# A change to a kernel

A Trainium2 kernel in raw Bass. Each change is traced through the code before it is run; then its result is given, and at the end why.

## The inputs

The reference program's inputs, by name, type and shape:

~~~text
x: float32 [64, 32, 256]
ctx_1024: float32 [64, 257, 256]
L0_xattn_Wq: float32 [256, 256]
L0_xattn_bq: float32 [256]
L0_xattn_Wk: float32 [256, 256]
L0_xattn_bk: float32 [256]
L0_xattn_Wv: float32 [256, 256]
L0_xattn_bv: float32 [256]
L0_xattn_Wo: float32 [256, 256]
L0_xattn_bo: float32 [256]
L0_attn_Wqkv: float32 [256, 768]
L0_attn_bqkv: float32 [768]
L0_attn_Wout: float32 [256, 256]
L0_attn_bout: float32 [256]
L0_attn_Wgate: float32 [256, 256]
L0_attn_bgate: float32 [256]
L0_attn_pos_bias: float32 [40, 16]
L0_ffn_w_gate: float32 [768, 256]
L0_ffn_w_up: float32 [768, 256]
L0_ffn_w_down: float32 [256, 768]
L1_xattn_Wq: float32 [256, 256]
L1_xattn_bq: float32 [256]
L1_xattn_Wk: float32 [256, 256]
L1_xattn_bk: float32 [256]
L1_xattn_Wv: float32 [256, 256]
L1_xattn_bv: float32 [256]
L1_xattn_Wo: float32 [256, 256]
L1_xattn_bo: float32 [256]
L1_attn_Wqkv: float32 [256, 768]
L1_attn_bqkv: float32 [768]
L1_attn_W1p: float32 [256, 64]
L1_attn_W2p: float32 [256, 64]
L1_attn_plucker_scale: float32 [16]
L1_attn_Wout: float32 [256, 256]
L1_attn_bout: float32 [256]
L1_ffn_w1_w: float32 [1024, 256]
L1_ffn_w1_s: float32 [1024]
L1_ffn_w2_w: float32 [1024, 256]
L1_ffn_w2_s: float32 [1024]
L1_ffn_h1_w: float32 [1024, 1024]
L1_ffn_h1_s: float32 [1024]
L1_ffn_h2_w: float32 [1024, 1024]
L1_ffn_h2_s: float32 [1024]
L1_ffn_w3_w: float32 [256, 1024]
L1_ffn_w3_s: float32 [256]
~~~

## The kernel

This version passes the check below. Parts that the changes do not touch are left out, as marked.

~~~python
import concourse.bass as bass
from concourse import mybir
from contextlib import ExitStack
F32, I16, U16 = mybir.dt.float32, mybir.dt.int16, mybir.dt.uint16
ALU = mybir.AluOpType
ACT = mybir.ActivationFunctionType
AX = mybir.AxisListType
P = 128
D = 256
KI = D // P
NSEQ = 64
L = 32
S = 257
T = NSEQ * L // P
SPT = P // L
H = 16
HD = D // H
G = 4
J = H // G
NL = 4
NT = T // NL
F0 = 768
# ... lines 23 to 25 left out
BLK = 512
NB = NSEQ * L // BLK
TPB = BLK // P
EPS = 1e-5
MAGIC = 12582912.0
QMAX = 32767.0
NLINE = 6
SLOT = 32
def perceiver(nc, A, out):
    ctx = ExitStack()
    with ctx:
        def sb(name, shape, dt=F32):
            return ctx.enter_context(nc.sbuf_tensor(name, shape, dt))
        def sem(name):
            return ctx.enter_context(nc.semaphore(name))
        def lanes(name):
            return [sem(f"{name}{l}") for l in range(NL)]
# ... lines 43 to 45 left out
        mask_hr = sb("mask_hr", [P, 4])
# ... lines 47 to 50 left out
        minus_half = sb("minus_half", [P, H])
# ... lines 52 to 68 left out
        LANE = 5888
        R1 = NL * LANE
        W0 = 2 * F0 // P * NSEQ * L
        RSIZE = W0 + 2 * 4608 + T * D + 1536
        R = sb("R", [P, RSIZE])
# ... lines 74 to 86 left out
        def put(at, sizes):
            places = []
            for s in sizes:
                places.append(at)
                at += s
            return places
        lane_at = [put(l * LANE, [256, 256, 2048, 512, 1024, 512, 256, 256, 256, 512]) for l in range(NL)]
        xn = [view(a[0], D) for a in lane_at]
# ... lines 95 to 98 left out
        kbd = [view(a[2], 2048) for a in lane_at]
        om = [view(a[2], D) for a in lane_at]
        kT = [view(a[3], D) for a in lane_at]
# ... lines 102 to 112 left out
        mv = [sb(f"mv{l}", [P, 2]) for l in range(NL)]
        vare = [sb(f"vare{l}", [P, 1]) for l in range(NL)]
        rstd = [sb(f"rstd{l}", [P, 1]) for l in range(NL)]
# ... lines 116 to 127 left out
        XN = a[6] + 512
        WT = XN + T * D
# ... lines 130 to 139 left out
        f_stats = sb("f_stats", [P, T, 6])
        f_mv = sb("f_mv", [P, T, 2])
        f_ve = sb("f_ve", [P, T])
        f_rstd = sb("f_rstd", [P, T])
        f_nmr = sb("f_nmr", [P, T])
        wmax = sb("wmax", [P, 3, 48, 1])
        wsc = sb("wsc", [P, 3, 48, 1])
        winv = sb("winv", [P, 3, 48, 1])
        W_PART = [P, 48 // NT, 32]
        f_stats4 = f_stats.rearrange("p (i l) c -> p i l c", l=NL)
        amax = sb("amax", [P, 2 * NF0, NB, 1])
        pmax = sb("pmax", [P, 5])
        allmax = sb("allmax", [P, 5])
        qsc = sb("qsc", [P, 5])
        qinv = sb("qinv", [P, 5])
        qus = sb("qus", [P, 1])
        xmax = sb("xmax", [P, 2])
        QX, QG, QU, QS, QO = range(5)
        a = put(NF0 * NSEQ * L, [256, 256, 512] + [KI * S] * 6 + [512] * 4 + [G * S] * 2 + [1024, 64, 256, 128, 128])
# ... lines 159 to 186 left out
        magic = sb("magic", [P, 1])
        ps = ctx.enter_context(nc.psum_tensor("ps", [P, 8, 512], F32))
        in_const, in_later_const = sem("in_const"), sem("in_later_const")
        in_x = sem("in_x")
        in_w = {k: sem(f"in_w_{k}") for k in ("x0", "a0", "nat", "x1", "a1", "ffn", "ffn2")}
        posmask_ready, gate_bias_ready, pl_scale_ready, consts_made = map(
            sem, ("posmask_ready", "gate_bias_ready", "pl_scale_ready", "consts_made"))
        ctxk_in = lanes("ctxk_in")
        names = ("stats_ready mv_ready vare_ready rstd_ready xn_ready xnT_ready xnT_copied x_biased "
                 "qk_ready v_ready k_masked qT_copied v_copied v_turned v_spread scores_ready scores_masked max_ready scores_shifted "
                 "probs_ready sum_ready pT_ready pT_copied o_ready o_normed oT_ready oT_copied oT_gated "
                 "gate_tanh y_ready x_updated "
                 "lines_in lines_mul lines_step lines_sq lines_sum q_slots k_slots "
                 "qk_slots_ready q_evac kT_copied").split()
        s = {n: sem(n) for n in names}
        def tile(n, l):
            return NL * n + l + 1
        dve_link = sem("dve_link")
        passed = {e: sem(f"{e}_passed") for e in ("act", "dve", "pool", "pe")}
        def after(eng, m, value):
            if not (isinstance(value, int) and value <= 0):
                eng.wait_ge(m, value)
        def stand(eng, e):
            eng.sem_inc(passed[e], 1)
        links = {}
        def link(eng, chain, ins):
            links[chain] = links.get(chain, 0) + 1
            ins.then_inc(chain, 1)
            eng.wait_ge(chain, links[chain])
        w_max, w_scale, w_inverse, w_divided, w_rounded = map(
            sem, ("w_max", "w_scale", "w_inverse", "w_divided", "w_rounded"))
        wT_quant, wT_turned, wT_copied = sem("wT_quant"), sem("wT_turned"), sem("wT_copied")
        f0_stats, f0_mv, f0_ve, f0_rstd, f0_pmax, f0_allmax, f0_scale = map(
            sem, ("f0_stats", "f0_mv", "f0_ve", "f0_rstd", "f0_pmax", "f0_allmax", "f0_scale"))
        f0_xn, f0_xna, f0_xmax, f0_xT, f0_xr, f0_xq, f0_ug, f0_ugc, f0_ugm = map(
            sem, ("f0_xn", "f0_xna", "f0_xmax", "f0_xT", "f0_xr", "f0_xq", "f0_ug", "f0_ugc", "f0_ugm"))
        f0_gi, f0_sg, f0_si, f0_sd, f0_g2, f0_ui, f0_gj, f0_o = map(
            sem, ("f0_gi", "f0_sg", "f0_si", "f0_sd", "f0_g2", "f0_ui", "f0_gj", "f0_o"))
        f0_or, f0_oq, f0_y, f0_x = map(sem, ("f0_or", "f0_oq", "f0_y", "f0_x"))
        c_last_in, c_vl_ps, c_vl_done, c_kl_done = map(sem, ("c_last_in", "c_vl_ps", "c_vl_done", "c_kl_done"))
# ... lines 227 to 237 left out
        def f0_part(k):
            gate, k = k < NF0 * NB, k % (NF0 * NB)
            return gate, k // NF0, k % NF0
        RING1, RING2, RING3 = (4, 5, 0, 1), (2, 3, 4, 5), (0, 1)
        block = ctx.enter_context(nc.Block())
        X0, A0, A1 = "x0", "a0", "a1"
        SLOTS0, SLOTS1 = 20, 28
        def run_lanes(eng, slots, stages):
            lag = slots // NL
            def a_round(i, steps, i_behind, steps_behind):
                for slot in range(slots):
                    for l in sorted(range(NL), key=lambda l: -((slot - lag * l) % slots)):
                        of_round, n = (steps_behind, i_behind) if slot < lag * l else (steps, i)
                        for at, step in of_round:
                            if at == (slot - lag * l) % slots:
                                step(l, n)
            behind = ()
            for enter, steps in stages:
                enter()
                a_round(0, steps, NT - 1, behind)
                with eng.Fori(1, NT) as i:
                    a_round(i, steps, i - 1, steps)
                behind = steps
            a_round(NT, (), NT - 1, behind)
        BASE = {X0: 0, A0: NT, A1: 2 * NT}
        NORM = {X0: 0, A0: NT, A1: 3 * NT}
        N1 = 2 * T
        WOUT = {X0: x0_wo, A0: a0_wout, A1: a1_wout}
        BOUT = {X0: BO0, A0: BOA, A1: BOB}
        BIAS_Q = {X0: BQ0, A0: BQA}
        BIAS_K = {X0: BK0, A0: BKA}
        BIAS_V = {X0: colb[:, BV0, :], A0: colb[:, BVA, :], A1: a1_bv[:, :]}
        N_CONST, N_LATER_CONST = 7, 6
        xl = x[:, :, :].rearrange("p (i l) d -> p i l d", l=NL)
        bank = [[ps[:, 2 * l + i, :] for i in range(2)] for l in range(NL)]
        def halves(ap):
            return ap.rearrange("p (a b) -> p a b", b=P)
# ... lines 275 to 282 left out
            def load_ctxk(l, i):
                sp.dma_start(ctxk[l], A["ctxk"][:, NL * i + l]).then_inc(ctxk_in[l], 16)
# ... lines 285 to 300 left out
                    sp.wait_ge(s["v_ready"], tile(i - 1, l))
# ... lines 302 to 325 left out
        def _(pe):
# ... lines 327 to 330 left out
            def project(dst, w, src, fo):
                for ki in range(KI):
                    r = mm(dst, w[:, ki, fo * P:(fo + 1) * P], src[:, ki, :], start=(ki == 0), stop=(ki == KI - 1))
                return r
            def project_rows(dst, src, w):
                for ki in range(KI):
                    r = mm(dst, src[:, ki, :], w[:, ki], start=(ki == 0), stop=(ki == KI - 1))
                return r
            def p_turn(kind, l, n):
                pe.wait_ge(s["xn_ready"], tile(n, l))
                for ki in range(KI):
                    r = tr(halves(bank[l][0])[:, ki, :], xn[l][:, ki * P:(ki + 1) * P], ident[:])
                r.then_inc(s["xnT_ready"], 1)
            def p_project(kind, l, n):
# ... lines 345 to 363 left out
                for fo in range(KI):
                    r = project(qk[:, KI + fo, :], wk, src, fo)
                r.then_inc(s["qk_ready"], 1)
                if kind == A0:
                    for fo in range(KI):
                        project(vb[:, KI + fo, :], a0_wg, xnT[l], fo)
                for fo in range(KI):
                    r = project(vb[:, fo, :], wv, src, fo)
                r.then_inc(s["v_ready"], 1)
            def p_slots(kind, l, n):
                pe.wait_ge(s["q_slots"], tile(n - BASE[A1], l))
                for g in range(G):
                    r = tr(bank[l][0][:, g * P:(g + 1) * P], qs[l][:, J * g:J * (g + 1), :], ident[:])
                pe.wait_ge(s["k_slots"], tile(n - BASE[A1], l))
                pe.wait_ge(s["v_copied"], tile(n, l))
                for g in range(G):
                    r = tr(bank[l][1][:, g * P:(g + 1) * P], ks[l][:, J * g:J * (g + 1), :], ident[:])
                r.then_inc(s["qk_slots_ready"], 1)
            def p_scores(kind, l, n):
                pe.wait_ge(s["k_masked"], tile(n, l))
                pe.wait_ge(s["qT_copied"], tile(n, l))
                if kind == A1:
                    sh = bank[l][0].rearrange("p (a c w r k) -> p a w r c k", a=KI, c=2, w=2, k=L)
                    for g in range(G):
                        for b in range(SPT):
                            r = mm(sh[b * L:(b + 1) * L, g // 2, g % 2],
                                   qT1[l][:, g * P + b * L:g * P + (b + 1) * L],
                                   kbd[l][:, (g * SPT + b) * P:(g * SPT + b + 1) * P], start=True, stop=True)
                else:
                    pe.wait_ge(s["v_copied"], tile(n, l))
                    if kind == A0:
                        pe.wait_ge(s["gate_tanh"], tile(n - BASE[A0], l))
                    stand(pe, "pe")
                    for ki in range(KI):
                        for b in range(SPT):
                            for w in range(2):
                                rows = slice(w * (P // 2), (w + 1) * (P // 2))
                                r = mm(bank[l][w][b * L:(b + 1) * L, ki * P:(ki + 1) * P],
                                       qT[l][rows, ki * P + b * L:ki * P + (b + 1) * L],
                                       kbd[l][rows, (ki * SPT + b) * P:(ki * SPT + b + 1) * P], start=True, stop=True)
                r.then_inc(s["scores_ready"], 1)
            def p_turn_probs(kind, l, n):
                pe.wait_ge(s["probs_ready"], tile(n, l))
                for g in range(G):
                    r = tr(bank[l][1][:, g * P:(g + 1) * P], pr[l][:, J * g:J * (g + 1), :], ident[:])
                r.then_inc(s["pT_ready"], 1)
            def p_values(kind, l, n):
                pe.wait_ge(s["v_spread"], tile(n, l))
                pe.wait_ge(s["pT_copied"], tile(n, l))
                o = bank[l][0][:, 0:D].rearrange("p (a r c e) -> p a c r e", a=KI, c=2, e=HD)
                for ki in range(KI):
                    for hh in range(2):
                        for b in range(SPT):
                            r = mm(o[b * L:(b + 1) * L, ki, hh], pT[l][:, 2 * ki + hh, b * L:(b + 1) * L],
                                   vbd[l][:, (ki * SPT + b) * 2 + hh, :].rearrange("p (r e) -> p r e", e=HD),
                                   start=True, stop=True)
                r.then_inc(s["o_ready"], 1)
            def p_turn_out(kind, l, n):
                pe.wait_ge(s["o_normed"], tile(n, l))
                for half in range(KI):
                    r = tr(bank[l][0][:, D + half * P:D + (half + 1) * P], om[l][:, half * P:(half + 1) * P], ident[:])
                r.then_inc(s["oT_ready"], 1)
            def p_out(kind, l, n):
                if kind == A0:
                    pe.wait_ge(s["oT_gated"], tile(n - BASE[A0], l))
                else:
                    pe.wait_ge(s["oT_copied"], tile(n if kind == X0 else n - NT, l))
                project_rows(bank[l][1][:, 0:D], oT[l], WOUT[kind]).then_inc(s["y_ready"], 1)
            pe.wait_ge(in_const, 16 * N_CONST)
            WEIGHTS = {"x0": 4, "a0": 3, "a1": 4}
            def attention(kind, w, steps):
                return (lambda: pe.wait_ge(in_w[w], 16 * WEIGHTS[w]),
                        [(at, lambda l, i, step=step: step(kind, l, i + (NORM if step is p_turn else BASE)[kind]))
                         for at, step in steps])
            steps_0 = [(2, p_turn), (4, p_project), (8, p_scores), (11, p_turn_probs), (13, p_values), (15, p_turn_out),
                       (17, p_out)]
            run_lanes(pe, SLOTS0, [attention(X0, "x0", steps_0), attention(A0, "a0", steps_0)])
            for l in range(NL):
                pe.wait_ge(s["x_updated"], tile(2 * NT - 1, l))
            k = 0
            for m in F0_WEIGHTS:
                pe.wait_ge(wT_quant, 3 * NT)
                w = w_nat[m].rearrange("p a b -> p (a b)")
                a_n, b_n = (NF0, KI) if m < 2 else (KI, NF0)
                for bi in range(b_n):
                    for ai in range(a_n):
# ... lines 450 to 458 left out
            for b in range(NB):
                pe.wait_ge(f0_xn if b < NB // 2 else f0_xna, TPB * (b % (NB // 2) + 1))
                for ki in range(KI):
                    for t in range(TPB):
# ... lines 463 to 473 left out
            def f0_down(b):
                pe.wait_ge(f0_oq, NF0 * (b + 1))
                for t in range(TPB):
                    if b:
                        pe.wait_ge(f0_x, 1 + TPB * (b - 1) + t + 1)
                    for f in range(NF0):
                        r = mm(ps[:, t, 0:D], oq[b % 2][:, f, t * P:(t + 1) * P], wdT[:, f, :],
                               start=(f == 0), stop=(f == NF0 - 1))
                    r.then_inc(f0_y, 1)
            yb, ob = ps[:, 7, 0:D], ps[:, 7, D:D + P]
            def c_turn(t):
                pe.wait_ge(s["xn_ready"], N1 + t + 1)
                for ki in range(KI):
                    r = tr(yb[:, ki * P:(ki + 1) * P], c_xn[:, ki * P:(ki + 1) * P], ident[:])
                r.then_inc(s["xnT_ready"], 1)
            def c_query(t):
                pe.wait_ge(s["xnT_copied"], N1 + t + 1)
                for fo in range(KI):
                    r = project(yb[:, fo * P:(fo + 1) * P], x1_wq, c_xnT, fo)
                r.then_inc(n_q, 1)
            def c_keys(u):
                for fo in range(KI):
                    for ki in range(KI):
                        r = mm(ps[:, 4, fo * D:(fo + 1) * D], x1_wk[:, ki, fo * P:(fo + 1) * P],
                               c_ctx[u][:, ki, 0:2 * P], start=(ki == 0), stop=(ki == KI - 1))
                r.then_inc(k_ready, 1)
            def c_values(u, c):
                for ki in range(KI):
                    r = mm(ps[:, 5, c * D:(c + 1) * D], c_ctx[u][:, ki, c * P:(c + 1) * P], x1_wv[:, ki, :],
                           start=(ki == 0), stop=(ki == KI - 1))
                if c:
                    r.then_inc(v_ready, 1)
            def c_scores(u):
                for half in range(2):
                    for g in (2 * half, 2 * half + 1):
                        rows = slice(g * L, (g + 1) * L)
                        for ki in range(KI):
                            r = mm(ps[ki * 2 * L:(ki + 1) * 2 * L, g, 0:S], c_q2[rows, ki, u, :],
                                   c_kT[u % 2][rows, ki, :], start=True, stop=True)
                    r.then_inc(c_s, 1)
            def c_turn_probs(n, par, k):
                after(pe, c_ptc, 2 * n + k)
                for g in (2 * k, 2 * k + 1):
                    for c in range(2):
                        at = ((g % 2) * 2 + c) * P
                        r = tr(ps[:, 6, at:at + P], c_p[par][:, g, c * P:(c + 1) * P], ident[:])
                r.then_inc(c_pt, 1)
            def c_outputs(n, u):
                pe.wait_ge(c_ptc, 2 * n + 2)
                pe.wait_ge(v_copied, n + 1)
                for ki in range(KI):
                    for c in range(2):
                        for g in range(G):
                            cols = slice(ki * P + g * L, ki * P + (g + 1) * L)
                            r = mm(ob[g * L:(g + 1) * L, ki * 2 * L:(ki + 1) * 2 * L], c_v[u][:, c, cols],
                                   c_pT[:, g, c, ki * 2 * L:(ki + 1) * 2 * L], start=(c == 0), stop=(c == 1))
                r.then_inc(c_o, 1)
            def c_project_out(i):
                pe.wait_ge(c_otc, SPT * (i + 1))
                project_rows(yb, c_oT, x1_wo).then_inc(c_y, 1)
# ... lines 534 to 615 left out
            def g_turn(b):
                pe.wait_ge(g_xn, b + 1)
                for ki in range(KI):
                    for t in range(TPB):
                        r = tr(ps[:, 6 + ki, t * P:(t + 1) * P], f_xn[:, t, ki * P:(ki + 1) * P], ident[:])
                    r.then_inc(g_xT, 1)
# ... lines 622 to 662 left out
        def _(act):
# ... lines 664 to 666 left out
            def a_xnT(kind, l, n):
                act.wait_ge(s["xnT_ready"], tile(n, l))
                af(xnT[l], halves(bank[l][0])[:, 0:KI, :], ACT.Copy).then_inc(s["xnT_copied"], 1)
# ... lines 670 to 674 left out
                act.wait_ge(s["qk_ready"], tile(n, l))
# ... lines 676 to 682 left out
            def a_values(kind, l, n):
                act.wait_ge(s["v_ready"], tile(n, l))
                for fo in range(KI):
                    r = af(vT[l][:, fo * P:(fo + 1) * P], bank[l][1][:, fo * P:(fo + 1) * P], ACT.Identity,
                           bias=BIAS_V[kind][:, fo:fo + 1])
                r.then_inc(s["v_copied"], 1)
            def a_oT(kind, l, n):
                act.wait_ge(s["oT_ready"], tile(n, l))
                af(oT[l], halves(bank[l][0])[:, KI:2 * KI, :], ACT.Copy).then_inc(s["oT_copied"], 1)
            def a_lines(kind, l, n):
                act.wait_ge(s["v_ready"], tile(n, l))
                af(pp[l][:, :, :, :], bank[l][1][:, D:D + 8 * H].rearrange("p (a h c) -> p a h c", a=2, c=4),
                   ACT.Copy).then_inc(s["lines_in"], 1)
            def a_gate(kind, l, n):
                act.wait_ge(s["v_ready"], tile(n, l))
                for fo in range(KI):
                    r = af(gT[l][:, fo, :], halves(bank[l][1])[:, KI + fo, :], ACT.Tanh, scale=0.5,
                           bias=hbg[:, fo:fo + 1])
                r.then_inc(s["gate_tanh"], 1)
            def a_exp(kind, l, n):
                act.wait_ge(s["scores_shifted"], tile(n, l))
                af(pr[l], sc[l], ACT.Exp).then_inc(s["probs_ready"], 1)
            def a_pT(kind, l, n):
                act.wait_ge(s["pT_ready"], tile(n, l))
                af(pT[l], bank[l][1].rearrange("p (g t) -> p g t", t=P), ACT.Copy).then_inc(s["pT_copied"], 1)
            act.wait_ge(in_const, 16 * N_CONST)
            act.wait_ge(gate_bias_ready, 4)
            act.wait_ge(consts_made, 1)
            def attention(kind, steps):
                return (lambda: None,
                        [(at, lambda l, i, step=step: step(kind, l, i + (NORM if step is a_xnT else BASE)[kind]))
                         for at, step in steps])
            run_lanes(act, SLOTS0, [
                attention(X0, [(3, a_xnT), (5, a_keys), (5, a_values), (10, a_exp), (12, a_pT), (16, a_oT)]),
                attention(A0, [(3, a_xnT), (5, a_keys), (5, a_values), (5, a_gate), (10, a_exp), (12, a_pT)])])
            for j, m in enumerate(F0_WEIGHTS):
                for c in range(3):
                    act.wait_ge(wT_turned, 3 * j + c + 1)
                    at = WT + 1536 * m + 512 * c
                    af(view(at, 512), ps[:, (3 * j + c) % 8, :], ACT.Copy).then_inc(wT_copied, 1)
            ugb = ug.rearrange("p f (b t) -> p f b t", t=BLK)
            gates, ups = ug[:, NF0:, :], ug[:, 0:NF0, :]
            act.wait_ge(f0_rstd, 2)
            for t in range(T // 2, T):
                af(xall[:, t, :], x[:, t, :], ACT.Identity, scale=f_rstd[:, t:t + 1], bias=f_nmr[:, t:t + 1])\
# ... lines 728 to 733 left out
            def f0_evacuate(k):
                gate, b, f = f0_part(k)
                act.wait_ge(f0_ug, k + 1)
                af(ugb[:, NF0 * gate + f, b, :], ps[:, k % 8, :], ACT.Copy).then_inc(f0_ugc, 1)
            def f0_gate_int(f):
                after(act, f0_g2, f - 2)
                af(g_int[f % 3], gates[:, f, :], ACT.Identity, scale=qinv[:, QG:QG + 1]).then_inc(f0_gi, 1)
            def f0_sigmoid(f):
                act.wait_ge(f0_gi, f + 1)
                af(gates[:, f, :], g_int[f % 3], ACT.Sigmoid, scale=qsc[:, QG:QG + 1]).then_inc(f0_sg, 1)
            def f0_sig_int(f):
                act.wait_ge(f0_sg, f + 1)
                after(act, f0_g2, f - 1)
                af(s_int[f % 2], gates[:, f, :], ACT.Copy, scale=65536.0).then_inc(f0_si, 1)
# ... lines 748 to 763 left out
            def f0_up_int(f):
                after(act, f0_o, f - 3)
                af(up_int[f % 4], ups[:, f, :], ACT.Identity, scale=qinv[:, QU:QU + 1]).then_inc(f0_ui, 1)
# ... lines 767 to 775 left out
            def f0_out_round(b):
                if b >= 2:
                    act.wait_ge(f0_y, TPB * (b - 1))
                for f in range(NF0):
                    af(oq[b % 2][:, f, :], ugb[:, f, b, :], ACT.Identity, scale=qinv[:, QO:QO + 1],
                       bias=magic[:, :]).then_inc(f0_or, 1)
# ... lines 782 to 786 left out
            def c_keys(par, n):
                act.wait_ge(k_ready, n + 1)
                for fo in range(KI):
                    r = af(c_kT[par][:, fo, 0:2 * P], ps[:, 4, fo * D:(fo + 1) * D], ACT.Identity,
                           bias=colb[:, BK1, fo:fo + 1])
                r.then_inc(k_copied, 1)
            def c_values(u, n):
                act.wait_ge(v_ready, n + 1)
                af(c_v[u].rearrange("p c e -> p (c e)"), ps[:, 5, :], ACT.Copy).then_inc(v_copied, 1)
            def c_exps(par, n):
                after(act, c_pt, 2 * (n - 1))
                for g in range(G):
                    if g % 2 == 0:
                        act.wait_ge(c_max, 2 * n + g // 2 + 1)
                    af(c_p[par][:, g, :], ps[:, g, 0:S], ACT.Exp, bias=c_nmx[par][:, g:g + 1],
                       accum_out=c_sum[par][:, g:g + 1]).then_inc(c_exp, 1)
            def c_step(i, u, first, last):
                n = SPT * i + u
                c_exps(u % 2, n)
                more = not (last and u >= 2)
                if more:
                    c_keys(u % 2, n + 2)
                if more:
                    after(act, c_o, n - 1)
                    c_values((u + 2) % 4, n + 2)
# ... lines 812 to 833 left out
            def g_turned(b):
                for ki in range(KI):
                    act.wait_ge(g_xT, 1 + 2 * b + ki + 1)
                    af(f_xnT[:, ki, :], ps[:, 6 + ki, :], ACT.Copy).then_inc(g_xTc, 1)
# ... lines 838 to 856 left out
        def _(dve):
            for m in free["dve"]:
                dve.sem_inc(m, 1)
            v = nc.vector
            def d_norm(kind, l, i, n):
                if kind == A0:
                    dve.wait_ge(s["x_updated"], tile(i, l))
                    stand(dve, "dve")
                v.bn_stats(stats[l][:, :], xl[:, i, l, :]).then_inc(s["stats_ready"], 1)
                dve.wait_ge(s["stats_ready"], tile(n, l))
                stand(dve, "dve")
                v.bn_aggr(mv[l][:, :], stats[l][:, :]).then_inc(s["mv_ready"], 1)
            def d_scale(kind, l, i, n):
                dve.wait_ge(s["rstd_ready"], tile(n, l))
                v.tensor_scalar(xn[l], xl[:, i, l, :], mv[l][:, 0:1], rstd[l][:, :], ALU.subtract, ALU.mult)\
                    .then_inc(s["xn_ready"], 1)
            def d_keys(kind, l, i, n):
                if kind == A1:
                    dve.wait_ge(s["qk_slots_ready"], tile(n - BASE[A1], l))
                    k = bank[l][1].rearrange("p (c k) -> p c k", k=L).unsqueeze(2).broadcast_to([P, H, J, L])
                    m = mask4[:, :].unsqueeze(1).unsqueeze(3).broadcast_to([P, H, J, L])
                    v.tensor_tensor(kbd[l].rearrange("p (c j k) -> p c j k", j=J, k=L), k, m, ALU.mult)\
                        .then_inc(s["k_masked"], 1)
                    return
                dve.wait_ge(s["kT_copied"], KI * tile(n, l))
                k = kT[l].rearrange("p (c k) -> p c k", k=L).unsqueeze(2).broadcast_to([P, 8, 4, L])
                m = mask_hr[:, :].unsqueeze(1).unsqueeze(3).broadcast_to([P, 8, 4, L])
                v.tensor_tensor(kbd[l][:, 0:8 * P].rearrange("p (c h k) -> p c h k", h=4, k=L), k, m, ALU.mult)\
                    .then_inc(s["k_masked"], 1)
            def d_turn_values(kind, l, i, n):
                dve.wait_ge(s["v_copied"], tile(n, l))
                v.transpose(vq[l], vT[l]).then_inc(s["v_turned"], 1)
            def d_slots(kind, l, i, n):
                m = n - BASE[A1]
                dve.wait_ge(s["qk_ready"], tile(n, l))
                for d, c, done in ((qs[l], 0, "q_evac"), (ks[l], 1, "k_slots")):
                    src = bank[l][0][:, c * D:(c + 1) * D].rearrange("p (h e) -> p h e", e=HD)
                    b = a1_bqk[:, c * D:(c + 1) * D].rearrange("p (h e) -> p h e", e=HD)
                    r = v.tensor_tensor(d[:, :, 0:HD], src, b, ALU.add)
                    if c == 1:
                        r.then_inc(s["q_evac"], 1)
            def d_lines(kind, l, i, n):
                m = n - BASE[A1]
                dve.wait_ge(s["lines_sq"], tile(m, l))
                v.tensor_reduce(lsq[l][:, :], lb[l][:, :, :], AX.X, ALU.add).then_inc(s["lines_sum"], 1)
                dve.wait_ge(s["lines_sum"], 2 * (NL * m + l) + 1)
                v.tensor_scalar(lsq[l][:, :], lsq[l][:, :], 1e-24, None, ALU.max).then_inc(s["lines_sum"], 1)
            def d_mask(kind, l, i, n):
                dve.wait_ge(s["scores_ready"], tile(n, l))
# ... lines 906 to 915 left out
            def d_max(kind, l, i, n):
                dve.wait_ge(s["scores_masked"], tile(n, l))
                v.tensor_reduce(nmx[l][:, :], sc[l], AX.X, ALU.max, negate=True).then_inc(s["max_ready"], 1)
            def d_shift(kind, l, i, n):
                dve.wait_ge(s["max_ready"], tile(n, l))
                v.tensor_tensor(sc[l], sc[l], nmx[l][:, :].unsqueeze(2).broadcast_to([P, H, L]), ALU.add)\
                    .then_inc(s["scores_shifted"], 1)
            def d_sums(kind, l, i, n):
                dve.wait_ge(s["probs_ready"], tile(n, l))
                v.tensor_reduce(rsum[l][:, :], pr[l], AX.X, ALU.add).then_inc(s["sum_ready"], 1)
                dve.wait_ge(s["sum_ready"], 2 * (NL * n + l) + 1)
                v.reciprocal(rinv[l][:, :].rearrange("p (a r c) -> p a c r", a=KI, c=2),
                             rsum[l][:, :].rearrange("p (a c r) -> p a c r", a=KI, c=2)).then_inc(s["sum_ready"], 1)
            def d_norm_out(kind, l, i, n):
                dve.wait_ge(s["sum_ready"], 2 * (NL * n + l) + 2)
                dve.wait_ge(s["o_ready"], tile(n, l))
                v.tensor_tensor(om[l].rearrange("p (h e) -> p h e", e=HD),
                                bank[l][0][:, 0:D].rearrange("p (h e) -> p h e", e=HD),
                                rinv[l][:, :].unsqueeze(2).broadcast_to([P, H, HD]), ALU.mult)\
                    .then_inc(s["o_normed"], 1)
            def d_gate_out(kind, l, i, n):
                dve.wait_ge(s["oT_ready"], tile(n, l))
                dve.wait_ge(s["gate_tanh"], tile(n - BASE[A0], l))
                v.scalar_tensor_tensor(oT[l], gT[l], 1.0, halves(bank[l][0])[:, KI:2 * KI, :], ALU.add, ALU.mult)\
                    .then_inc(s["oT_gated"], 1)
            def d_add(kind, l, i, n):
                dve.wait_ge(s["y_ready"], tile(n, l))
                dve.wait_ge(s["x_biased"], tile(n - BASE[kind] + NORM[kind], l))
                v.tensor_tensor(xl[:, i, l, :], xl[:, i, l, :], bank[l][1][:, 0:D], ALU.add)\
                    .then_inc(s["x_updated"], 1)
            def w_part(m, i):
                return [a.rearrange("p (i b) c -> p i b c", i=NT)[:, i] for a in
                        (w_nat[m], wmax[:, m], wsc[:, m], winv[:, m])]
            def d_w_max(kind, m, i, n):
                if m < 3:
                    w, wm, ws, wi = w_part(m, i)
                    v.tensor_reduce(wm, w, AX.X, ALU.max, apply_absolute_value=True).then_inc(w_max, 1)
            def d_w_scale(kind, m, i, n):
                if m < 3:
                    w, wm, ws, wi = w_part(m, i)
                    dve.wait_ge(w_max, 3 * i + m + 1)
                    v.tensor_scalar(ws, wm, 1.0 / 7.0, 1e-12, ALU.mult, ALU.max).then_inc(w_scale, 1)
            def d_w_inverse(kind, m, i, n):
                if m < 3:
                    w, wm, ws, wi = w_part(m, i)
                    dve.wait_ge(w_scale, 3 * i + m + 1)
                    v.reciprocal(wi, ws).then_inc(w_inverse, 1)
            def d_w_divide(kind, m, i, n):
                if m < 3:
                    w, wm, ws, wi = w_part(m, i)
                    dve.wait_ge(w_inverse, 3 * i + m + 1)
                    v.tensor_tensor(w, w, wi.broadcast_to(W_PART), ALU.mult).then_inc(w_divided, 1)
            def d_w_round(kind, m, i, n):
                if m < 3:
                    w, wm, ws, wi = w_part(m, i)
                    dve.wait_ge(w_divided, 3 * i + m + 1)
                    v.tensor_scalar(w, w, MAGIC, None, ALU.add).then_inc(w_rounded, 1)
            def d_w_multiply(kind, m, i, n):
                if m < 3:
                    w, wm, ws, wi = w_part(m, i)
                    dve.wait_ge(w_rounded, 3 * i + m + 1)
                    v.scalar_tensor_tensor(w, w, -MAGIC, ws.broadcast_to(W_PART), ALU.add, ALU.mult)\
                        .then_inc(wT_quant, 1)
            def d_f_stats(kind, l, i, n):
                dve.wait_ge(s["x_updated"], tile(n, l))
                v.bn_stats(f_stats4[:, i, l, :], xl[:, i, l, :]).then_inc(f0_stats, 1)
            def attention(kind, steps, enter=lambda: None):
                return (enter, [(at, lambda l, i, step=step: step(
                    kind, l, i, i + (NORM if step in (d_norm, d_scale) else BASE)[kind])) for at, step in steps])
            v.memset(magic[:, :], MAGIC)
            v.memset(minus_half[:, :], -0.5).then_inc(consts_made, 1)
            dve.wait_ge(in_const, 16 * N_CONST)
            v.tensor_scalar(hbg[:, :], colb[:, BG, :], 0.5, None, ALU.mult).then_inc(gate_bias_ready, 1)
            v.tensor_scalar(half4[:, :], mask4[:, :], 0.5, None, ALU.mult).then_inc(gate_bias_ready, 1)
            for n, at in enumerate((BQ0, BQA)):
                v.tensor_scalar(qb[:, n, :], colb[:, at, :], 0.25, None, ALU.mult).then_inc(gate_bias_ready, 1)
            dve.wait_ge(in_x, 32)
            def enter_a0():
                dve.wait_ge(in_later_const, 16 * N_LATER_CONST)
                v.tensor_tensor(posmask[:, :], posmask[:, :], causal[:, :], ALU.add).then_inc(posmask_ready, 1)
                v.tensor_scalar(plscale[:, :], plscale[:, :], 4.0, None, ALU.mult).then_inc(pl_scale_ready, 1)
                dve.wait_ge(pl_scale_ready, 1)
                v.tensor_tensor(plsc[:, :, :], plscale[:, :].unsqueeze(2).broadcast_to([P, H, NLINE]),
                                plsign[:, :].unsqueeze(1).broadcast_to([P, H, NLINE]), ALU.mult)\
                    .then_inc(pl_scale_ready, 1)
                dve.wait_ge(posmask_ready, 1)
                dve.wait_ge(in_w["nat"], 48)
            run_lanes(dve, SLOTS0, [
                attention(X0, [(0, d_norm), (1, d_scale), (6, d_keys), (6, d_turn_values), (9, d_mask), (9, d_max),
                               (9, d_shift), (11, d_sums), (14, d_norm_out), (18, d_add)]),
                attention(A0, [(0, d_norm), (1, d_scale), (6, d_keys), (6, d_turn_values), (9, d_mask),
                               (9, d_max), (9, d_shift), (11, d_sums), (14, d_norm_out),
                               (16, d_gate_out), (18, d_add),
                               (2, d_w_max), (3, d_w_scale), (4, d_w_inverse), (8, d_w_divide), (12, d_w_round),
                               (15, d_w_multiply), (19, d_f_stats)], enter_a0)])
            def scales(i0, i1, done):
                dve.wait_ge(f0_allmax, done)
                link(dve, dve_link, v.tensor_scalar(qsc[:, i0:i1], allmax[:, i0:i1], 1.0 / QMAX, 1e-12,
                                                    ALU.mult, ALU.max))
                v.reciprocal(qinv[:, i0:i1], qsc[:, i0:i1]).then_inc(f0_scale, 1)
                dve.wait_ge(f0_scale, done)
            def quantized(o, i, k):
                return v.tensor_scalar(o, i, -MAGIC, qsc[:, k:k + 1], ALU.add, ALU.mult)
            def absmax(o, i):
                v.tensor_reduce(o, i, AX.X, ALU.max, apply_absolute_value=True).then_inc(f0_ugm, 1)
# ... lines 1021 to 1023 left out
            for t in range(T):
                v.bn_aggr(f_mv[:, t, :], f_stats[:, t, :]).then_inc(f0_mv, 1)
            dve.wait_ge(f0_rstd, 1)
            for t in range(T // 2):
                v.tensor_scalar(xall[:, t, :], x[:, t, :], f_mv[:, t, 0:1], f_rstd[:, t:t + 1],
                                ALU.subtract, ALU.mult).then_inc(f0_xn, 1)
            for h, done in enumerate((f0_xn, f0_xna)):
                dve.wait_ge(done, T // 2)
# ... lines 1032 to 1047 left out
            def f0_product(f):
                if f % 2:
                    dve.wait_ge(f0_sd, f // 2 + 1)
                else:
                    dve.wait_ge(f0_si, f // 2 + 1)
                v.tensor_tensor(gates[:, f, :], s_int[f % 2], g_int[f % 3], ALU.mult).then_inc(f0_g2, 1)
# ... lines 1054 to 1094 left out
            def f0_out_quant(b):
                for f in range(NF0):
                    dve.wait_ge(f0_or, NF0 * b + f + 1)
                    quantized(oq[b % 2][:, f, :], oq[b % 2][:, f, :], QO).then_inc(f0_oq, 1)
            def f0_add(b):
                for t in range(TPB):
                    dve.wait_ge(f0_y, TPB * b + t + 1)
                    xt = x[:, TPB * b + t, :]
                    v.tensor_tensor(xt, xt, ps[:, t, 0:D], ALU.add).then_inc(f0_x, 1)
            def c_stat(t):
                v.bn_stats(c_stats[:, :], x[:, t, :]).then_inc(s["stats_ready"], 1)
                dve.wait_ge(s["stats_ready"], N1 + t + 1)
                stand(dve, "dve")
                v.bn_aggr(c_mv[:, :], c_stats[:, :]).then_inc(s["mv_ready"], 1)
            def c_scale(t):
                dve.wait_ge(s["rstd_ready"], N1 + t + 1)
                dve.wait_ge(s["xnT_ready"], N1 + t)
                v.tensor_scalar(c_xn, x[:, t, :], c_mv[:, 0:1], c_rstd[:, :], ALU.subtract, ALU.mult).then_inc(s["xn_ready"], 1)
            def c_copy_turned(t):
                dve.wait_ge(s["xnT_ready"], N1 + t + 1)
                v.tensor_copy(c_xnT, halves(ps[:, 7, 0:D])).then_inc(s["xnT_copied"], 1)
            def c_spread_query(t):
                dve.wait_ge(n_q, t + 1)
                for fo in range(KI):
                    for hh in range(2):
                        r = v.tensor_scalar(c_q2[:, fo, :, hh * L:(hh + 1) * L],
                                            ps[:, 7, fo * P:(fo + 1) * P].rearrange("p (u q) -> p u q", q=L),
                                            colb[:, BQ1, fo:fo + 1], par[:, 2 + hh:3 + hh], ALU.add, ALU.mult)
                r.then_inc(n_q2, 1)
            def c_evacuate(n):
                after(dve, c_o, n)
                for k in range(2):
                    dve.wait_ge(c_pt, 2 * n + k + 1)
                    v.tensor_copy(c_pT[:, 2 * k:2 * k + 2, :, :].rearrange("p g c t -> p (g c t)"), ps[:, 6, :])\
                        .then_inc(c_ptc, 1)
            def c_extract(n, u):
                dve.wait_ge(c_o, n + 1)
                o = ps[:, 7, D:D + P].rearrange("p (a t) -> p a t", a=KI)
                v.scalar_tensor_tensor(c_half, o[:, :, 0:L], par[:, 0:1],
                                       vlast_seq[:, :, n, :].broadcast_to([P, KI, L]), ALU.mult, ALU.add)\
                    .then_inc(c_halved, 1)
                dve.wait_ge(c_halved, n + 1)
                v.scalar_tensor_tensor(c_oT[:, :, u * L:(u + 1) * L], o[:, :, L:2 * L], par[:, 1:2], c_half,
                                       ALU.mult, ALU.add).then_inc(c_otc, 1)
            def c_add(i):
                dve.wait_ge(c_y, i + 1)
                dve.wait_ge(s["x_biased"], N1 + i + 1)
                v.tensor_tensor(x[:, i, :], x[:, i, :], ps[:, 7, 0:D], ALU.add).then_inc(c_x, 1)
# ... lines 1143 to 1235 left out
        def _(pool):
            p = nc.gpsimd
            def rsqrt(l, n):
                pool.wait_ge(s["mv_ready"], tile(n, l))
                stand(pool, "pool")
                p.tensor_scalar(vare[l][:, :], mv[l][:, 1:2], EPS, None, ALU.add).then_inc(s["vare_ready"], 1)
                pool.wait_ge(s["vare_ready"], tile(n, l))
                p.tensor_tensor(rstd[l][:, :], vare[l][:, :], minus_half[:, 0:1],
                                ALU.pow).then_inc(s["rstd_ready"], 1)
            def bias(l, i, n, k):
                pool.wait_ge(s["xn_ready"], tile(n, l))
                p.tensor_tensor(xl[:, i, l, :], xl[:, i, l, :], rowb[:, k, :], ALU.add)\
                    .then_inc(s["x_biased"], 1)
            pool.wait_ge(consts_made, 1)
            pool.wait_ge(in_const, 16 * N_CONST)
            pool.wait_ge(gate_bias_ready, 4)
            def attention(kind, steps):
                return (lambda: None, [(at, lambda l, i, step=step: step(kind, l, i)) for at, step in steps])
            def b_rsqrt(kind, l, i):
                rsqrt(l, i + NORM[kind])
            def b_bias(kind, l, i):
                bias(l, i, i + NORM[kind], BOUT[kind])
            def b_values(kind, l, i):
                pool.wait_ge(s["v_turned"], tile(i + BASE[kind], l))
                p.tensor_tensor(vbd[l].rearrange("p c (r e) -> p c r e", e=HD),
                                vq[l].rearrange("p (c e) -> p c e", e=HD).unsqueeze(2).broadcast_to([P, H, J, HD]),
                                (half4 if kind == A0 else mask4)[:, :].unsqueeze(1).unsqueeze(3).broadcast_to([P, H, J, HD]),
                                ALU.mult)\
                    .then_inc(s["v_spread"], 1)
            run_lanes(pool, SLOTS0, [attention(kind, [(0, b_rsqrt), (2, b_bias), (7, b_values)]) for kind in (X0, A0)])
            pool.wait_ge(f0_mv, T)
            p.tensor_scalar(f_ve[:, :], f_mv[:, :, 1], EPS, None, ALU.add).then_inc(f0_ve, 1)
            p.tensor_scalar(f_nmr[:, :], f_mv[:, :, 0], -1.0, None, ALU.mult).then_inc(f0_ve, 1)
            pool.wait_ge(f0_ve, 2)
            p.tensor_tensor(f_rstd[:, :], f_ve[:, :], minus_half[:, 0:T], ALU.pow).then_inc(f0_rstd, 1)
            pool.wait_ge(f0_rstd, 1)
            p.tensor_tensor(f_nmr[:, :], f_nmr[:, :], f_rstd[:, :], ALU.mult).then_inc(f0_rstd, 1)
            def all_max(k):
                pool.wait_ge(f0_pmax, k + 1)
                p.partition_all_reduce(allmax[:, k:k + 1], pmax[:, k:k + 1], P, bass.bass_isa.ReduceOp.max)\
                    .then_inc(f0_allmax, 1)
            for k in (QX, QG, QU, QS):
                all_max(k)
            def c_rsqrt(t):
                pool.wait_ge(s["mv_ready"], N1 + t + 1)
                stand(pool, "pool")
                p.tensor_scalar(c_ve[:, :], c_mv[:, 1:2], EPS, None, ALU.add).then_inc(s["vare_ready"], 1)
                pool.wait_ge(s["vare_ready"], N1 + t + 1)
                p.tensor_tensor(c_rstd[:, :], c_ve[:, :], minus_half[:, 0:1], ALU.pow).then_inc(s["rstd_ready"], 1)
            def c_bias(t):
                pool.wait_ge(s["xn_ready"], N1 + t + 1)
                p.tensor_tensor(x[:, t, :], x[:, t, :], rowb[:, BO1, :], ALU.add).then_inc(s["x_biased"], 1)
            def c_shift(u, i):
                pool.wait_ge(ctx_in[u], 16 * (i + 1))
                p.tensor_tensor(c_ctx[u][:, :, 0:S - 1], c_ctx[u][:, :, 0:S - 1],
                                c_ctx[u][:, :, S - 1:S].broadcast_to([P, KI, S - 1]), ALU.subtract).then_inc(ctx_shifted, 1)
            def c_step(i, u, first, last):
                n = SPT * i + u
                if not (last and u >= 1):
                    c_shift((u + 3) % SPT, i + (u + 3) // SPT)
                pool.wait_ge(c_rinv, n + 1)
                p.tensor_tensor(c_p[u % 2][:, :, 0:S - 1], c_p[u % 2][:, :, 0:S - 1],
                                c_inv[u % 2][:, :].unsqueeze(2).broadcast_to([P, G, S - 1]), ALU.mult).then_inc(c_nrm, 1)
                if u == 0 and not last:
                    c_rsqrt(i + 1)
                if u == 2 and not last:
                    c_bias(i + 1)
# ... lines 1303 to 1347 left out
            def g_rsqrt(b):
                pool.wait_ge(g_mvd, TPB * b + TPB)
                stand(pool, "pool")
                p.tensor_scalar(g_ve[:, :], g_mv[:, :, 1], EPS, None, ALU.add).then_inc(g_ved, 1)
                pool.wait_ge(g_ved, b + 1)
                p.tensor_tensor(g_rstd[:, :], g_ve[:, :], minus_half[:, 0:TPB], ALU.pow).then_inc(g_rs, 1)
            with pool.Fori(0, NB) as b:
                g_rsqrt(b)
def kernel(**inputs):
# ... lines 1357 to 1360 left out
    def cols(w):
        return np.ascontiguousarray(w.reshape(-1, P, w.shape[1]).transpose(1, 0, 2))
    def over(v):
        return np.ascontiguousarray(np.broadcast_to(v.reshape(1, -1), (P, v.size)))
    def rows(w):
        o, i = w.shape
        return np.ascontiguousarray(w.reshape(o // P, P, i).transpose(1, 0, 2).reshape(P, 48, 32))
    def feat(v):
        return v.reshape(KI, P).T
# ... lines 1370 to 1416 left out
    A = {k: nc.dram_tensor(f"in_{k}", v.shape, F32, kind="ExternalInput").ap() for k, v in arrays.items()}
    out = nc.dram_tensor("out", (P, T, D), F32, kind="ExternalOutput").ap()
# ... lines 1419 to 1423 left out
~~~

## The check

Each version is built for the chip and then run in the instruction-level simulator with its race detector on. The run must end, and the outputs must be finite and agree with the reference within bounds. A version can fail by a data race, a semaphore race, a deadlock, NaN or inf, wrong values, a read of memory that it has not written, or a refusal by the build. The simulator fills memory that was never written with NaN and refuses most reads of bytes that still belong to an earlier tile. The race detector takes semaphore waits and drains, with what follows from them, as order. Queue order serves between TensorE's matmuls and transposes, except in the row-tile case below; on another engine it does not order a compute instruction's write after an earlier compute instruction's read, whatever the distance. It also counts as data races, when nothing orders them, two engines on one PSUM bank and 32-partition quadrant, reads included; two matmuls from different row tiles of one tiling mode into one bank and quadrant; and two Pool instructions in which different Q7 cores both read or both write the same 16 partitions, the cores being counted from each operand's start partition. A wait on an engine's compute instruction covers its earlier compute instructions. Most reads of SBUF or PSUM bytes last written under another tensor's name are refused, padding included.

## Change 1, to the kernel above

~~~diff
--- before.py
+++ after.py
@@ -146,6 +146,7 @@
         wsc = sb("wsc", [P, 3, 48, 1])
         winv = sb("winv", [P, 3, 48, 1])
         W_PART = [P, 48 // NT, 32]
+        w_int = [sb(f"w_int{m}", W_PART, I16) for m in range(3)]
         f_stats4 = f_stats.rearrange("p (i l) c -> p i l c", l=NL)
         amax = sb("amax", [P, 2 * NF0, NB, 1])
         pmax = sb("pmax", [P, 5])
@@ -193,7 +194,7 @@
             sem, ("posmask_ready", "gate_bias_ready", "pl_scale_ready", "consts_made"))
         ctxk_in = lanes("ctxk_in")
         names = ("stats_ready mv_ready vare_ready rstd_ready xn_ready xnT_ready xnT_copied x_biased "
-                 "qk_ready v_ready k_masked qT_copied v_copied v_turned v_spread scores_ready scores_masked max_ready scores_shifted "
+                 "qk_ready v_ready k_masked k_spread qT_copied v_copied v_turned v_spread scores_ready scores_masked max_ready scores_shifted "
                  "probs_ready sum_ready pT_ready pT_copied o_ready o_normed oT_ready oT_copied oT_gated "
                  "gate_tanh y_ready x_updated "
                  "lines_in lines_mul lines_step lines_sq lines_sum q_slots k_slots "
@@ -213,8 +214,7 @@
             links[chain] = links.get(chain, 0) + 1
             ins.then_inc(chain, 1)
             eng.wait_ge(chain, links[chain])
-        w_max, w_scale, w_inverse, w_divided, w_rounded = map(
-            sem, ("w_max", "w_scale", "w_inverse", "w_divided", "w_rounded"))
+        w_max, w_scale, w_inverse, w_rounded = map(sem, ("w_max", "w_scale", "w_inverse", "w_rounded"))
         wT_quant, wT_turned, wT_copied = sem("wT_quant"), sem("wT_turned"), sem("wT_copied")
         f0_stats, f0_mv, f0_ve, f0_rstd, f0_pmax, f0_allmax, f0_scale = map(
             sem, ("f0_stats", "f0_mv", "f0_ve", "f0_rstd", "f0_pmax", "f0_allmax", "f0_scale"))
@@ -380,7 +380,10 @@
                     r = tr(bank[l][1][:, g * P:(g + 1) * P], ks[l][:, J * g:J * (g + 1), :], ident[:])
                 r.then_inc(s["qk_slots_ready"], 1)
             def p_scores(kind, l, n):
-                pe.wait_ge(s["k_masked"], tile(n, l))
+                if kind == A0:
+                    pe.wait_ge(s["k_spread"], tile(n - BASE[A0], l))
+                else:
+                    pe.wait_ge(s["k_masked"], tile(n if kind == X0 else n - NT, l))
                 pe.wait_ge(s["qT_copied"], tile(n, l))
                 if kind == A1:
                     sh = bank[l][0].rearrange("p (a c w r k) -> p a w r c k", a=KI, c=2, w=2, k=L)
@@ -435,9 +438,11 @@
                 return (lambda: pe.wait_ge(in_w[w], 16 * WEIGHTS[w]),
                         [(at, lambda l, i, step=step: step(kind, l, i + (NORM if step is p_turn else BASE)[kind]))
                          for at, step in steps])
-            steps_0 = [(2, p_turn), (4, p_project), (8, p_scores), (11, p_turn_probs), (13, p_values), (15, p_turn_out),
-                       (17, p_out)]
-            run_lanes(pe, SLOTS0, [attention(X0, "x0", steps_0), attention(A0, "a0", steps_0)])
+            run_lanes(pe, SLOTS0, [
+                attention(X0, "x0", [(2, p_turn), (4, p_project), (8, p_scores), (11, p_turn_probs), (13, p_values),
+                                    (15, p_turn_out), (17, p_out)]),
+                attention(A0, "a0", [(2, p_turn), (4, p_project), (8, p_scores), (11, p_turn_probs), (13, p_values),
+                                    (15, p_turn_out), (17, p_out)])])
             for l in range(NL):
                 pe.wait_ge(s["x_updated"], tile(2 * NT - 1, l))
             k = 0
@@ -868,8 +873,8 @@
                 v.bn_aggr(mv[l][:, :], stats[l][:, :]).then_inc(s["mv_ready"], 1)
             def d_scale(kind, l, i, n):
                 dve.wait_ge(s["rstd_ready"], tile(n, l))
-                v.tensor_scalar(xn[l], xl[:, i, l, :], mv[l][:, 0:1], rstd[l][:, :], ALU.subtract, ALU.mult)\
-                    .then_inc(s["xn_ready"], 1)
+                v.scalar_tensor_tensor(xn[l], xl[:, i, l, :], mv[l][:, 0:1], rstd[l][:, :].broadcast_to([P, D]),
+                                       ALU.subtract, ALU.mult).then_inc(s["xn_ready"], 1)
             def d_keys(kind, l, i, n):
                 if kind == A1:
                     dve.wait_ge(s["qk_slots_ready"], tile(n - BASE[A1], l))
@@ -964,18 +969,12 @@
                 if m < 3:
                     w, wm, ws, wi = w_part(m, i)
                     dve.wait_ge(w_inverse, 3 * i + m + 1)
-                    v.tensor_tensor(w, w, wi.broadcast_to(W_PART), ALU.mult).then_inc(w_divided, 1)
-            def d_w_round(kind, m, i, n):
-                if m < 3:
-                    w, wm, ws, wi = w_part(m, i)
-                    dve.wait_ge(w_divided, 3 * i + m + 1)
-                    v.tensor_scalar(w, w, MAGIC, None, ALU.add).then_inc(w_rounded, 1)
+                    v.tensor_tensor(w_int[m][:, :, :], w, wi.broadcast_to(W_PART), ALU.mult).then_inc(w_rounded, 1)
             def d_w_multiply(kind, m, i, n):
                 if m < 3:
                     w, wm, ws, wi = w_part(m, i)
                     dve.wait_ge(w_rounded, 3 * i + m + 1)
-                    v.scalar_tensor_tensor(w, w, -MAGIC, ws.broadcast_to(W_PART), ALU.add, ALU.mult)\
-                        .then_inc(wT_quant, 1)
+                    v.tensor_tensor(w, w_int[m][:, :, :], ws.broadcast_to(W_PART), ALU.mult).then_inc(wT_quant, 1)
             def d_f_stats(kind, l, i, n):
                 dve.wait_ge(s["x_updated"], tile(n, l))
                 v.bn_stats(f_stats4[:, i, l, :], xl[:, i, l, :]).then_inc(f0_stats, 1)
@@ -1003,11 +1002,10 @@
             run_lanes(dve, SLOTS0, [
                 attention(X0, [(0, d_norm), (1, d_scale), (6, d_keys), (6, d_turn_values), (9, d_mask), (9, d_max),
                                (9, d_shift), (11, d_sums), (14, d_norm_out), (18, d_add)]),
-                attention(A0, [(0, d_norm), (1, d_scale), (6, d_keys), (6, d_turn_values), (9, d_mask),
-                               (9, d_max), (9, d_shift), (11, d_sums), (14, d_norm_out),
-                               (16, d_gate_out), (18, d_add),
-                               (2, d_w_max), (3, d_w_scale), (4, d_w_inverse), (8, d_w_divide), (12, d_w_round),
-                               (15, d_w_multiply), (19, d_f_stats)], enter_a0)])
+                attention(A0, [(0, d_norm), (1, d_scale), (2, d_w_max), (3, d_w_scale), (4, d_w_inverse),
+                               (6, d_turn_values), (8, d_w_divide), (9, d_mask), (9, d_max), (9, d_shift),
+                               (11, d_sums), (14, d_norm_out), (15, d_w_multiply), (16, d_gate_out), (18, d_add),
+                               (19, d_f_stats)], enter_a0)])
             def scales(i0, i1, done):
                 dve.wait_ge(f0_allmax, done)
                 link(dve, dve_link, v.tensor_scalar(qsc[:, i0:i1], allmax[:, i0:i1], 1.0 / QMAX, 1e-12,
@@ -1255,6 +1253,12 @@
                 rsqrt(l, i + NORM[kind])
             def b_bias(kind, l, i):
                 bias(l, i, i + NORM[kind], BOUT[kind])
+            def b_keys(kind, l, i):
+                pool.wait_ge(s["kT_copied"], KI * tile(i + BASE[kind], l))
+                k = kT[l].rearrange("p (c k) -> p c k", k=L).unsqueeze(2).broadcast_to([P, 8, 4, L])
+                m = mask_hr[:, :].unsqueeze(1).unsqueeze(3).broadcast_to([P, 8, 4, L])
+                p.tensor_tensor(kbd[l][:, 0:8 * P].rearrange("p (c h k) -> p c h k", h=4, k=L), k, m, ALU.mult)\
+                    .then_inc(s["k_spread"], 1)
             def b_values(kind, l, i):
                 pool.wait_ge(s["v_turned"], tile(i + BASE[kind], l))
                 p.tensor_tensor(vbd[l].rearrange("p c (r e) -> p c r e", e=HD),
@@ -1262,14 +1266,9 @@
                                 (half4 if kind == A0 else mask4)[:, :].unsqueeze(1).unsqueeze(3).broadcast_to([P, H, J, HD]),
                                 ALU.mult)\
                     .then_inc(s["v_spread"], 1)
-            run_lanes(pool, SLOTS0, [attention(kind, [(0, b_rsqrt), (2, b_bias), (7, b_values)]) for kind in (X0, A0)])
-            pool.wait_ge(f0_mv, T)
-            p.tensor_scalar(f_ve[:, :], f_mv[:, :, 1], EPS, None, ALU.add).then_inc(f0_ve, 1)
-            p.tensor_scalar(f_nmr[:, :], f_mv[:, :, 0], -1.0, None, ALU.mult).then_inc(f0_ve, 1)
-            pool.wait_ge(f0_ve, 2)
-            p.tensor_tensor(f_rstd[:, :], f_ve[:, :], minus_half[:, 0:T], ALU.pow).then_inc(f0_rstd, 1)
-            pool.wait_ge(f0_rstd, 1)
-            p.tensor_tensor(f_nmr[:, :], f_nmr[:, :], f_rstd[:, :], ALU.mult).then_inc(f0_rstd, 1)
+            run_lanes(pool, SLOTS0, [
+                attention(X0, [(0, b_rsqrt), (2, b_bias), (7, b_values)]),
+                attention(A0, [(0, b_rsqrt), (2, b_bias), (6, b_keys), (7, b_values)])])
             def all_max(k):
                 pool.wait_ge(f0_pmax, k + 1)
                 p.partition_all_reduce(allmax[:, k:k + 1], pmax[:, k:k + 1], P, bass.bass_isa.ReduceOp.max)\
~~~

### Trace

1. The hunks, in order.
   - `w_int`: three I16 tiles of `W_PART`.
   - Names: `k_spread` added; `w_divided` dropped.
   - `p_scores`: A0 waits on `k_spread`, other kinds on `k_masked`, with A1's count shifted.
   - PE `run_lanes`: step lists written out per kind.
   - `d_scale`: `tensor_scalar` becomes `scalar_tensor_tensor` with `rstd` broadcast.
   - Weight rounding: `d_w_divide` writes `w_int`, `d_w_round` is gone, and `d_w_multiply` reads `w_int`.
   - DVE A0 list: `d_keys` and `d_w_round` removed, the rest reordered.
   - Pool: `b_keys` added at slot 6 of A0. Seven lines after `run_lanes` are removed: `pool.wait_ge(f0_mv, T)`, then the instructions making `f_ve`, `f_nmr` and `f_rstd`, with their waits and increments.

2. Constants: T = 64*32/128 = 16, NT = 4, NL = 4, SLOTS0 = 20, lag 5. `W_PART` is [128, 12, 32], so `w_int` costs 3 * 768 = 2304 bytes per partition. R alone is 24576 + 9216 + 4096 + 1536 = 39424 fp32 = 157696 bytes. The other tiles are partly left out, so the total cannot be formed.

3. Does any printed line still use `w_divided`? The old uses were the increment in `d_w_divide` and the wait in `d_w_round`, both gone. `d_w_multiply` waits `w_rounded` at `3 * i + m + 1`, and `d_w_divide` now increments it. With lag 5, m = 0, 1, 2 divide at global slots 8, 13, 18 of a round, then m = 0 at 28. Counts 1, 2, 3, then 4 thus come in m order. Closed.

4. Is `w_int[m]` overwritten before its last reader ends? Round 0 multiplies at 15, 20, 25, and round 1 divides at 28, 33, 38. Queue order on DVE does not settle a write after a read. For m = 0, a later `d_norm` runs between 15 and 28 (lane 3 at 15, lane 0 at 20): it issues `bn_stats` and then does `dve.wait_ge(s["stats_ready"], tile(n, l))`. The lane 0 one at 20 covers the multiply at 15. For m = 1 (multiply at 20) the `d_norm` at 25 serves, and for m = 2 (25) the one at 30. In round 3 the final multiplies of m = 1 and m = 2 fall in the tail, and nothing divides into the same `w_int[m]` after its final multiply.

5. Is the multiply's in-place write of `w` ordered after the divide's read of `w`? The wait on `w_rounded` is that order. Every `w_int` element read was written by the divide of the same i. Both instructions have two SBUF inputs at partition 0, so start quadrants agree. The quotient is at most about 7 in size, well inside int16. The Trainium skill does not say how VectorE rounds into int16; in-range finite values result in any case.

6. Is `d_scale` the same formula? (xl − mean) then times `rstd` broadcast over D = 256. The scalar is the `mv` column as before, the `rstd` wait precedes it, and both tensor inputs are SBUF at partition 0. Same value.

7. Do the `k_spread` counts match? Pool increments once per `b_keys`; global slots for lanes 0 to 3 are 6, 11, 16, 21, then lane 0 of i = 1 at 26. So the count after (i, l) is 4i + l + 1. PE waits `tile(n - BASE[A0], l)` with n = i + 4, the same number: 1 first, 10 for i = 2, l = 1, and 16 at the end. `k_masked` in X0 still goes 1 to 16 under `tile(n, l)`. For A1, n − NT starts at 4, tile 17, which matches A0 no longer incrementing it. No mismatch.

8. May Pool write `kbd` while PE or DVE still uses it? `om[l]` shares `a[2]` with `kbd[l]`. `b_keys` waits `kT_copied` at `KI * tile(n, l)`. The ACT key body is partly left out, but it waits `qk_ready` for tile n. That increment follows, on PE, the previous `p_scores` and `p_turn_out`, and `p_turn_out` waited `o_normed`, so DVE's `om` write was over. Conversely, the later `om` write waits `o_ready`, which follows PE's scores and so `k_spread`.

9. May ACT overwrite `kT` while Pool reads it? ACT's next keys wait `qk_ready` of n + 1. PE issues that after `p_scores` of n, which waited `k_spread`, hence Pool's completed read. `mask_hr` was already usable in X0, and Pool waits `in_const` too. `b_keys` has the broadcast pattern of `b_values`, all SBUF, starting at partition 0.

10. Can the slots form a cycle around `b_keys`? Pool at slot 6 waits on ACT at 5, which waits on PE at 4. PE scores at 8 wait on Pool at 6. Each wait points to an earlier slot. With `d_keys` gone from DVE, its wait on `kT_copied` goes too; `d_turn_values` still waits `v_copied`, which ACT issues after the keys in the same slot. `run_lanes` therefore ends.

11. The removed Pool tail: who now produces `f0_rstd`? It had two increments: `p.tensor_tensor(f_rstd...).then_inc(f0_rstd, 1)` and the `f_nmr` multiply. Both are deleted and the diff adds none elsewhere. Consumers remain: DVE `dve.wait_ge(f0_rstd, 1)` after the sixteen `bn_aggr`, and ACT `act.wait_ge(f0_rstd, 2)` before the second half of `xall`.

12. Could an unseen line supply it? The diff adds nothing in those regions. Before the change, Pool's own `pool.wait_ge(f0_rstd, 1)` and ACT's wait for 2 match exactly the two Pool increments; a third unseen one, not ordered with those two, would have left those waits meetable by different increments in a kernel that passed. So `f0_rstd` likely stays at 0.

13. Following the stall: DVE issues its `bn_aggr`, then stops at `f0_rstd` ≥ 1, so `f0_xn` never rises. PE completes the weight transposes, then stops at `f0_xn` ≥ 4 in the `for b in range(NB)` loop. ACT copies the turned weights, then stops at `f0_rstd` ≥ 2. Pool moves on to `all_max(QX)` and waits `f0_pmax` ≥ 1; the maxima come after the normalised rows, which DVE and ACT cannot produce. The reads of unwritten `f_rstd` and `f_nmr` lie behind those waits, so they are not reached.

14. Weighing: the attention rounds show no race in the printed lines, and the new `kbd` writer is ordered by `kT_copied` and `k_spread`. The missing `f0_rstd` producer stops DVE, ACT, PE and Pool on every schedule. A space refusal cannot be excluded by sum but nothing points to it. The forecast is a deadlock after the second attention stage.

Verdict before the run: it deadlocks (chance of passing: 2 in 100).

### Result

The version deadlocked.

~~~text
DeadlockException: Deadlock detected!
simulate(): machine quiescent with 72 timeline(s) still parked — deadlock:
  core 0 I-141: parked on SemWait { wait: SyncWait { sync_type: semaphore, id: 194, ant_name: Some("f0_gj"), wait_mode: sem_ge_imm, wait_value: Some(2), wait_reg: None }, receive_overhead_ns: 0 }
  core 0 I-1509: parked on SemWait { wait: SyncWait { sync_type: semaphore, id: 179, ant_name: Some("f0_xn"), wait_mode: sem_ge_imm, wait_value: Some(4), wait_reg: None }, receive_overhead_ns: 29 }
~~~

## Trying a fix

Step 11 found this fault: the Pool lines that raise `f0_rstd` twice were deleted with the rewritten `run_lanes` call. I-1509, parked on `f0_xn` at least 4, is the PE wait of step 13; I-141 waits for `f0_gj` at least 2, further downstream. The seven lines must return.

~~~diff
--- before.py
+++ after.py
@@ -1270,4 +1270,11 @@
                 attention(X0, [(0, b_rsqrt), (2, b_bias), (7, b_values)]),
                 attention(A0, [(0, b_rsqrt), (2, b_bias), (6, b_keys), (7, b_values)])])
+            pool.wait_ge(f0_mv, T)
+            p.tensor_scalar(f_ve[:, :], f_mv[:, :, 1], EPS, None, ALU.add).then_inc(f0_ve, 1)
+            p.tensor_scalar(f_nmr[:, :], f_mv[:, :, 0], -1.0, None, ALU.mult).then_inc(f0_ve, 1)
+            pool.wait_ge(f0_ve, 2)
+            p.tensor_tensor(f_rstd[:, :], f_ve[:, :], minus_half[:, 0:T], ALU.pow).then_inc(f0_rstd, 1)
+            pool.wait_ge(f0_rstd, 1)
+            p.tensor_tensor(f_nmr[:, :], f_nmr[:, :], f_rstd[:, :], ALU.mult).then_inc(f0_rstd, 1)
             def all_max(k):
                 pool.wait_ge(f0_pmax, k + 1)
~~~

The restored lines wait for the sixteen `bn_aggr` counts, write `f_ve`, `f_nmr` and `f_rstd`, and bring `f0_rstd` to 2, which frees DVE and ACT and then PE. No counts or tiles are added. The remaining risk is a fault that the deadlock hid, such as int16 rounding in the weights. The trace found the accesses to `kbd` and `w_int` ordered, so a pass is likely. Chance of passing: 85 in 100.

The patched version passed the check.

The pass confirms that restoring the seven lines cures the deadlock; it was not run on a chip. The patch keeps `b_keys`, `k_spread` and `w_int`, adds no order beyond what the kernel had before the change, and takes back only the deletion of the seven lines. The lines printed show no other place to mend. That the `f0_gj` wait stands "further downstream" was a guess at left-out lines. The pass does not prove each hunk of the change alone.

## Why change 1 failed

The deciding rule comes from the code: a wait needs an increment that somebody issues. Before the change, Pool issued both increments of `f0_rstd` after its lanes, once `f0_mv` had reached T, so the counts 1 and 2 that DVE and ACT wait for were always met. The repair computes the values again as well as raising the semaphore.

A chip would hang too (not run); the Trainium skill's page on debugging hangs lists unsatisfiable semaphore waits as a usual cause.

The trace in hindsight. The forecast was right. Steps 11 and 13 decided it, by asking who still raises `f0_rstd` and by following the stall to the PE wait that the message reports. Step 12 took an unseen third increment to be unlikely, by inference over left-out lines. The message supports it: an increment reached from elsewhere would have let DVE past its wait for 1, behind which it raises `f0_xn` or reads the unwritten `f_rstd`. Step 5 left the rounding into int16 open; the patched version shows only that the values stay within bounds in the simulator. Step 8 leaned on the partly left-out key body, and step 2 left the space total open; the build did go through to simulation. The trace did not name the `f0_gj` wait, whose line is not printed. No second fault showed.

To carry over. When a diff removes lines, list every semaphore that those lines increment, search every engine for waits that remain on it, and check that the increments left still reach their counts.
